# A change to a kernel

A Trainium2 kernel in Tile for eight cores. Each change is traced through the code before it is run; then its result is given, and at the end why.

## The inputs

From the reference program:

~~~python
kernel_name = 'mk_adj_preln_d4_adj_r2_f03cf6'
~~~

The reference program's inputs, by name, type and shape, before any split over the cores:

~~~text
x: bfloat16 [4096, 128]
adj: bfloat16 [4096, 4096]
L0_gnn_W: bfloat16 [128, 128]
L0_gnn_b: bfloat16 [128]
L1_gnn_W: bfloat16 [128, 128]
L1_gnn_b: bfloat16 [128]
L2_gnn_weight: bfloat16 [128, 128]
L2_gnn_a_l: bfloat16 [128]
L2_gnn_a_r: bfloat16 [128]
L2_gnn_b: bfloat16 [128]
L3_gnn_gat_W: bfloat16 [3, 128, 128]
L3_gnn_gat_a: bfloat16 [3, 256, 1]
L3_gnn_edge_Wih: bfloat16 [384, 128]
L3_gnn_edge_Whh: bfloat16 [384, 128]
L3_gnn_edge_bih: bfloat16 [384]
L3_gnn_edge_bhh: bfloat16 [384]
L3_gnn_node_Wih: bfloat16 [384, 128]
L3_gnn_node_Whh: bfloat16 [384, 128]
L3_gnn_node_bih: bfloat16 [384]
L3_gnn_node_bhh: bfloat16 [384]
~~~

## The kernel

This version passes the check below. Parts that the changes do not touch are left out, as marked.

~~~python
from concourse import mybir
import concourse.bass as bass
from concourse.kernels.custom_comms.mesh import tile_mesh_allgather_device
A8 = ("core_a", "core_b", "hbm")
BF = mybir.dt.bfloat16
F32 = mybir.dt.float32
I32 = mybir.dt.int32
OP = mybir.AluOpType
AF = mybir.ActivationFunctionType
AX = mybir.AxisListType
G8 = [list(range(8))]
BIG = 2.0 ** 100
SIZES = [3, 3, 3, 2, 3, 3, 3, 2, 3, 3, 2, 2]
STAGE = 3
def input_shard_spec():
    return {"x": (A8, None), "adj": (A8, None)}
def units():
    out, u = [], 0
    for s in SIZES:
        out.append([(u + k, k) for k in range(s)])
        u += s
    return out
def kernel(tc, ins, outs):
    nc = tc.nc
    out = outs[0]
    V, S, P, T = nc.vector, nc.scalar, nc.gpsimd, nc.tensor
    UN = units()
    ET = mybir.EngineType
    with tc.sbuf_pool(name="sb", bufs=1) as sb, tc.psum_pool(name="ps", bufs=1) as pp, \
            tc.manual_schedule(engines={ET.PE, ET.Activation, ET.DVE, ET.SP, ET.Pool}):
        def pA(shape=(128, 512), dtype=F32):
            return pp.tile(list(shape), dtype, tag="A", bufs=4, name="A")
        def pB():
            return pp.tile([128, 2, 512], F32, tag="B", bufs=2, name="B")
        def st(shape, dtype, name, tag=None, bufs=1):
            if tag is None:
                return sb.tile(list(shape), dtype, name=name)
            return sb.tile(list(shape), dtype, tag=tag, bufs=bufs, name=name)
        def mm(o, l, r, start, stop):
            T.matmul(o, l, r, start=start, stop=stop, skip_group_check=True)
        def allgather(dst, src):
            tile_mesh_allgather_device(tc, dst, src, "R p f -> S p R f", replica_groups=G8)
        S.preload_act_table_set("natural_log_exp_and_others")
# ... lines 44 to 46 left out
        adj_src = ins["adj"][:, :].rearrange("(p t) j -> p t j", t=4)
        wn = st((128, 2, 128), BF, "wn")
        nc.scalar.dma_start(out=wn[:, 0, :], in_=ins["L0_gnn_W"][:, :])
        b0 = st((128, 128), BF, "b0")
        nc.scalar.dma_start(out=b0[:], in_=ins["L0_gnn_b"][:].partition_broadcast(128))
        for t in range(4):
            for h in range(2):
                nc.sync.dma_start(
                    out=adj[:, t, h * 2048:(h + 1) * 2048], in_=adj_src[:, t, h * 2048:(h + 1) * 2048])
        nc.sync.dma_start(out=wn[:, 1, :], in_=ins["L1_gnn_W"][:, :])
        ident = st((128, 128), BF, "ident")
        idf = st((128, 128), F32, "idf")
        ones = st((128, 128), BF, "ones")
# ... lines 60 to 63 left out
        V.memset(ones[:], 1.0)
        P.affine_select(out=ident[:], in_=ones[:], pattern=[[-1, 128]], base=0, channel_multiplier=1,
                        compare_op=OP.is_equal, fill=0.0)
        V.memset(onesf[:], 1.0)
        P.affine_select(out=noti[:], in_=ones[:], pattern=[[-1, 128]], base=0, channel_multiplier=1,
                        compare_op=OP.not_equal, fill=0.0)
        P.affine_select(out=idf[:], in_=onesf[:], pattern=[[-1, 128]], base=0, channel_multiplier=1,
                        compare_op=OP.is_equal, fill=0.0)
        P.affine_select(out=tri[:], in_=ones[:], pattern=[[1, 128]], base=0, channel_multiplier=-1,
                        compare_op=OP.is_gt, fill=0.0)
        P.iota(iota[:], pattern=[[1, 128]], base=0, channel_multiplier=0, allow_small_or_imprecise_dtypes=True)
        eps = st((128, 1), F32, "eps")
        V.memset(eps[:], 1e-5)
        zero4 = st((128, 4), BF, "zero4")
        V.memset(zero4[:], 0.0)
# ... lines 79 to 83 left out
        def ln_pair(xs, p, u, rstd):
            for q in range(2):
                V.bn_stats(bst[:, 2 * p + q, :], xs[:, 2 * p + q, :])
            for q in range(2):
                V.bn_aggr(mv[:, 2 * p + q, :], bst[:, 2 * p + q, :])
            sl = slice(2 * p, 2 * p + 2)
            S.activation(out=lnv[:, sl], in_=mv[:, sl, 1], func=AF.Ln, bias=eps[:, 0:1])
            S.activation(out=rstd[:, sl], in_=lnv[:, sl], func=AF.Exp, scale=-0.5)
            for q in range(2):
                V.tensor_scalar(out=u[:, q, :], in0=xs[:, 2 * p + q, :], scalar1=mv[:, 2 * p + q, 0:1], scalar2=0.0,
                                op0=OP.subtract, op1=OP.max)
        def transposed_pair(u, dtype=BF, copy=None):
            ps = pA((128, 2, 128), dtype)
            for q in range(2):
                T.transpose(ps[:, q, :], u[:, q, :], (ident if dtype == BF else idf)[:])
            uT = st((128, 2, 128), dtype, "uT", tag="uT" + ("" if dtype == BF else "f"), bufs=2)
            (copy or S.copy)(uT[:], ps[:])
            return uT
        rs0 = st((128, 4), F32, "rs0")
        sup0 = st((128, 4, 128), F32, "sup0", tag="x2k", bufs=2)
        psw = pA((128, 128), BF)
        T.transpose(psw[:], wn[:, 0, :], ident[:])
# ... lines 106 to 130 left out
        def pass_unit(lhs_t, s, c, table, F, start, stop):
            mm(acc(lhs_t)[:, 0:F], adjT[:, s, c, lhs_t * 128:(lhs_t + 1) * 128], table[:, 0:F], start, stop)
        def chunk(t, h, on_dve=False):
            src = adj[:, t, h * 2048:(h + 1) * 2048]
            if on_dve:
# ... lines 136 to 145 left out
        def degree(t):
            V.scalar_tensor_tensor(out=deg[:, t, 0:1], in0=rsum[:, t, 0:1], scalar=1.0, in1=rsum[:, t, 1:2],
                                   op0=OP.add, op1=OP.add)
            V.tensor_scalar(out=deg[:, t, 1:2], in0=deg[:, t, 0:1], scalar1=1e-30, scalar2=None, op0=OP.max)
        def degree2(t):
            S.activation(out=deg[:, t, 2:3], in_=deg[:, t, 1:2], func=AF.Ln)
            S.activation(out=deg[:, t, 2:3], in_=deg[:, t, 2:3], func=AF.Exp, scale=-0.5)
        def payload0(t):
            V.scalar_tensor_tensor(out=dis[:, t:t + 1], in0=deg[:, t, 0:1], scalar=0.0, in1=deg[:, t, 2:3],
                                   op0=OP.is_gt, op1=OP.mult)
            V.tensor_scalar(out=pay0[:, t, 0:128], in0=sup0[:, t, :], scalar1=dis[:, t:t + 1], scalar2=None, op0=OP.mult)
            V.tensor_copy(pay0[:, t, 128:129], dis[:, t:t + 1])
        def send0(k):
            lo, n = [(0, 2), (2, 1), (3, 1)][k]
            allgather(full0[k][:].rearrange("p r t f -> p r (t f)"), pay0[:, lo:lo + n, :].rearrange("p t f -> p (t f)"))
        def diag0(t):
            mm(acc(t)[:, 0:129], ident[:], pay0[:, t, 0:129], True, False)
        def pass0(ss, ts, stop=False):
            for t in ts:
                for s in ss:
                    for c in range(8):
                        pass_unit(t, s, c, f0(s, c), 129, False, stop and s == ss[-1] and c == 7)
        chunk(0, 0)
        ps = pA((128, 4, 128))
# ... lines 170 to 207 left out
        dg = st((128, 4), F32, "dg")
# ... lines 209 to 222 left out
        gw = st((128, 3, 128), BF, "gw")
# ... lines 224 to 227 left out
        gru_n = st((128, 4, 3, 128), BF, "gru_n")
        brow = st((2, 2, 512), BF, "brow")
# ... lines 230 to 255 left out
        V.tensor_tensor(out=w2l[:], in0=w4[:], in1=w2[:, 128:132], op=OP.subtract)
# ... lines 257 to 263 left out
        V.tensor_scalar(out=d1[:, :, 0], in0=dg[:], scalar1=1.0, scalar2=None, op0=OP.add)
        V.tensor_copy(d1h[:], d1[:, :, 0])
        V.tensor_tensor(out=d1[:, :, 1], in0=d1[:, :, 0], in1=d1h[:], op=OP.subtract)
# ... lines 267 to 269 left out
        def stageA1(p):
            for t in (2 * p, 2 * p + 1):
                V.scalar_tensor_tensor(out=x1[:, t, :], in0=acc(t)[:, 0:128], scalar=dis[:, t:t + 1], in1=x[:, t, :],
                                       op0=OP.mult, op1=OP.add)
            us[p] = st((128, 2, 128), BF, "u", tag="u", bufs=2)
            ln_pair(x1, p, us[p], rs1)
        def stageC1(p):
            uT = transposed_pair(us[p])
            psl[p] = pA((128, 2, 128))
            for q in range(2):
                mm(psl[p][:, q, :], uT[:, q, :], wT[:, 1, :], q == 0, True)
        def stageB1(p):
            for q in range(2):
                t = 2 * p + q
                V.tensor_scalar(out=pay1[:, t, :], in0=psl[p][:, q, :], scalar1=rs1[:, t:t + 1], scalar2=dis[:, t:t + 1],
                                op0=OP.mult, op1=OP.mult)
            allgather(full1[p][:].rearrange("p r t f -> p r (t f)"),
                      pay1[:, 2 * p:2 * p + 2, :].rearrange("p t f -> p (t f)"))
# ... lines 288 to 290 left out
        def flags(g):
            for k in range(3):
                if k >= SIZES[g]:
                    mm(psf[:, g, k, :], ident[:], zero4[:], False, True)
                    continue
                u = UN[g][k][0]
                s, c = u // 8, u % 8
                for t in range(4):
                    mm(psf[:, g, k, t:t + 1], adj4[:, t, c * 128:(c + 1) * 128, s], ones[:, 0:1], first[0], True)
                    first[0] = False
# ... lines 301 to 332 left out
        def pass1(t, s):
            for c in range(8):
                pass_unit(t, s, c, f1(s, c), 128, False, s == 3 and c == 7)
# ... lines 336 to 341 left out
        V.tensor_scalar(out=flag[:], in0=psf, scalar1=0.0, scalar2=None, op0=OP.is_gt)
        fl1 = st((128, 12, 3), BF, "fl1")
        V.tensor_reduce(out=fl1[:], in_=flag[:], axis=AX.X, op=OP.max)
# ... lines 345 to 347 left out
        V.tensor_tensor(out=prev1[:, :, 2], in0=fl1[:, :, 0], in1=fl1[:, :, 1], op=OP.add)
# ... lines 349 to 356 left out
        V.tensor_reduce(out=mean[:], in_=mvs[:, :, 0], axis=AX.X, op=OP.add)
        V.tensor_scalar(out=mean[:], in0=mean[:], scalar1=0.125, scalar2=None, op0=OP.mult)
        dm = st((128, 8), F32, "dm")
        V.tensor_scalar(out=dm[:], in0=mvs[:, :, 0], scalar1=mean[:, 0:1], scalar2=None, op0=OP.subtract)
        V.tensor_tensor(out=dm[:], in0=dm[:], in1=dm[:], op=OP.mult)
        V.tensor_tensor(out=dm[:], in0=dm[:], in1=mvs[:, :, 1], op=OP.add)
        var = st((128, 1), F32, "var")
        V.tensor_reduce(out=var[:], in_=dm[:], axis=AX.X, op=OP.add)
        V.tensor_scalar(out=var[:], in0=var[:], scalar1=512.0 / 4095.0, scalar2=1e-38, op0=OP.mult, op1=OP.max)
        S.activation(out=var[:], in_=var[:], func=AF.Ln)
        S.activation(out=var[:], in_=var[:], func=AF.Exp, scale=0.5)
        V.tensor_scalar(out=var[:], in0=var[:], scalar1=1e-6, scalar2=None, op0=OP.add)
# ... lines 369 to 371 left out
        V.tensor_scalar(out=dgm[:, 0, :], in0=idf[:], scalar1=mean[:, 0:1], scalar2=rstd[:, 0:1], op0=OP.mult, op1=OP.mult)
        V.tensor_scalar(out=dgm[:, 1, :], in0=idf[:], scalar1=rstd[:, 0:1], scalar2=None, op0=OP.mult)
        pos1 = st((128, 12, 3), F32, "pos1")
        V.scalar_tensor_tensor(out=pos1[:], in0=psp[:], scalar=1.0, in1=fl1[:], op0=OP.add, op1=OP.mult)
        V.tensor_scalar(out=pos1[:], in0=pos1[:], scalar1=-1.0, scalar2=None, op0=OP.add)
        npos1 = st((128, 12, 3), F32, "npos1")
        V.tensor_scalar(out=npos1[:], in0=pos1[:], scalar1=-1.0, scalar2=None, op0=OP.mult)
        oh = st((128, 32, 128), BF, "oh")
        def act_onehots(cols, dst):
            oab = st((128, 4, 128), BF, "oab", tag="oab", bufs=2)
            for k, c in enumerate(cols):
                S.activation(out=oab[:, k, :], in_=iota[:], func=AF.Abs, bias=c)
            S.activation(out=dst, in_=oab[:, 0:len(cols), :], func=AF.Relu, scale=-1.0, bias=1.0)
# ... lines 385 to 413 left out
        adjC1 = R1[:, 0:6144].rearrange("p (g i) -> p g i", g=12)
        mskC1 = R1[:, 6144:12288].rearrange("p (g i) -> p g i", g=12)
        def stageA2(p):
            for t in (2 * p, 2 * p + 1):
                V.scalar_tensor_tensor(out=x2[:, t, :], in0=acc(t)[:, 0:128], scalar=dis[:, t:t + 1], in1=mr_bc[:, 1, :],
                                       op0=OP.mult, op1=OP.mult)
            for t in (2 * p, 2 * p + 1):
                V.tensor_tensor(out=x2[:, t, :], in0=x2[:, t, :], in1=x1b[:, t, :], op=OP.add)
            us[p] = st((128, 2, 128), BF, "u", tag="u", bufs=2)
            ln_pair(x2, p, us[p], rs2)
        def stageC2(p):
            uT = transposed_pair(us[p])
            psl[p] = pA((128, 2, 132))
            for q in range(2):
                mm(psl[p][:, q, :], uT[:, q, :], w2[:], q == 0, False)
                mm(psl[p][:, q, 128:132], uT[:, q, :], w2l[:], False, True)
        def stageB2(p):
            for q in range(2):
                t = 2 * p + q
                S.activation(out=ex[:, t, :], in_=psl[p][:, q, 128:132], func=AF.Exp, scale=rs2[:, t:t + 1])
            for q in range(2):
                t = 2 * p + q
                V.tensor_scalar(out=pay2[:, t, 0:128], in0=psl[p][:, q, 0:128], scalar1=rs2[:, t:t + 1],
                                scalar2=ex[:, t, 2:3], op0=OP.mult, op1=OP.mult)
            V.tensor_copy(pay2[:, 2 * p:2 * p + 2, 128:130], ex[:, 2 * p:2 * p + 2, 2:4])
            allgather(full2[p][:].rearrange("p r t f -> p r (t f)"),
                      pay2[:, 2 * p:2 * p + 2, :].rearrange("p t f -> p (t f)"))
        def compact1(g):
            ps = pA()
            for u, k in UN[g]:
                mm(ps[:], oh[:, u, :], adjTu[:, u, :], k == 0, k == SIZES[g] - 1)
            S.copy(adjC1[:, g, :], ps[:])
        for t in range(2):
            pass1(t, 2)
            pass1(t, 3)
        ps2 = pA((128, 12, 4))
        for g in range(12):
            for u, k in UN[g]:
                mm(ps2[:, g, :], oh[:, u, :], flag[:, g, k, :], g == 0 and k == 0, k == SIZES[g] - 1)
        fl2 = st((128, 3, 4, 4), BF, "fl2")
        prev2 = st((128, 3, 4, 4), BF, "prev2")
# ... lines 455 to 457 left out
        V.tensor_tensor(out=prev2[:, :, 2, :], in0=prev2[:, :, 1, :], in1=fl2[:, :, 1, :], op=OP.add)
        V.tensor_tensor(out=prev2[:, :, 3, :], in0=prev2[:, :, 2, :], in1=fl2[:, :, 2, :], op=OP.add)
        pass1(2, 2)
        pass1(2, 3)
        psp2 = pA((128, 48))
        mm(psp2[:], tri[:], fl2[:].rearrange("p a b t -> p (a b t)"), True, False)
        mm(psp2[:], ones[:], prev2[:].rearrange("p a b t -> p (a b t)"), False, True)
        pass1(3, 2)
        pass1(3, 3)
        pos2 = st((128, 12, 4), F32, "pos2")
        npos2 = st((128, 12, 4), F32, "npos2")
        oh2 = st((128, 12, 4, 128), BF, "oh2", tag="oh2")
        def positions2():
            V.scalar_tensor_tensor(out=pos2[:].rearrange("p g t -> p (g t)"), in0=psp2[:], scalar=1.0,
                                   in1=fl2[:].rearrange("p a b t -> p (a b t)"), op0=OP.add, op1=OP.mult)
            V.tensor_scalar(out=pos2[:], in0=pos2[:], scalar1=-1.0, scalar2=None, op0=OP.add)
            V.tensor_scalar(out=npos2[:], in0=pos2[:], scalar1=-1.0, scalar2=None, op0=OP.mult)
        def onehots2(eng, t, gs):
            for g in gs:
                eng.tensor_scalar(out=oh2[:, g, t, :], in0=iota[:], scalar1=pos2[:, g, t:t + 1], scalar2=None, op0=OP.is_equal)
        stageA2(0)
        compact1(0)
# ... lines 480 to 493 left out
        V.tensor_tensor(out=wd[:], in0=ex[:, :, 0], in1=ex[:, :, 3], op=OP.max)
        V.scalar_tensor_tensor(out=wd[:], in0=dg[:], scalar=0.0, in1=wd[:], op0=OP.not_equal, op1=OP.mult)
        wdd = st((128, 4, 128), BF, "wdd")
        gd = st((128, 4, 128), BF, "gd")
        for t in range(4):
            V.tensor_scalar(out=gd[:, t, :], in0=ident[:], scalar1=ex[:, t, 0:1], scalar2=None, op0=OP.mult)
            V.tensor_scalar(out=wdd[:, t, :], in0=ident[:], scalar1=wd[:, t:t + 1], scalar2=None, op0=OP.mult)
        for g in range(5, 7):
            compact1(g)
        psg = pA()
        mm(psg[:], ones[:], gd[:].rearrange("p t f -> p (t f)"), True, True)
        S.copy(gbc[:], psg[:])
        x2b = st((128, 4, 128), F32, "x2b", tag="x2b")
        V.tensor_tensor(out=x2b[:], in0=x2[:], in1=alr[:, 2, :].unsqueeze(1).to_broadcast([128, 4, 128]), op=OP.add)
        ic = st((128, 4), F32, "ic")
        V.reciprocal(ic[:], ex[:, :, 1])
        V.tensor_scalar(out=ic[:], in0=ic[:], scalar1=1e-12, scalar2=None, op0=OP.mult)
        for g in range(7, 12):
            compact1(g)
        onehots2(V, 1, range(12))
        onehots2(V, 2, range(8))
        act_onehots([npos2[:, 8 + k, 2:3] for k in range(4)], oh2[:, 8:12, 2, :])
        adjC2 = st((128, 4, 3, 128), BF, "adjC2")
        mskC2 = st((128, 4, 3, 128), BF, "mskC2")
        def compact2(t):
            ps = pA((128, 3, 128))
            for G in range(3):
                for k in range(4):
                    g = 4 * G + k
                    mm(ps[:, G, :], oh2[:, g, t, :], adjC1[:, g, t * 128:(t + 1) * 128], G == 0 and k == 0, k == 3)
            S.copy(adjC2[:, t, :, :], ps[:])
            V.tensor_scalar(out=mskC2[:, t, :, :], in0=adjC2[:, t, :, :], scalar1=0.0, scalar2=None, op0=OP.is_gt)
        def gather1(table, F, dst):
            per = 512 // F
            for n, g0 in enumerate(range(0, 12, per)):
                gs = list(range(g0, min(g0 + per, 12)))
                ps = pA((128, len(gs), F))
                for g in gs:
                    for u, k in UN[g]:
                        mm(ps[:, g - g0, :], oh[:, u, :], table(u), g == g0 and k == 0, k == SIZES[g] - 1)
                (S.copy if n % 2 == 0 else V.tensor_copy)(dst[:, g0:g0 + len(gs), :], ps[:])
        R2 = st((128, 16384), BF, "R2", tag="adjT")
        hW = R2[:, 0:4608].rearrange("p (t g f) -> p t g f", t=4, g=3)
        hT2 = R2[:, 4608:6144].rearrange("p (g t f) -> p g t f", g=3, t=4)
        h1C = R2[:, 6144:7680].rearrange("p (g f) -> p g f", g=12)
        xb1 = R2[:, 7680:9240].rearrange("p (g f) -> p g f", g=12)
        for t in range(2):
            compact2(t)
        gather1(lambda u: f2(u), 130, xb1)
        for t in range(2, 4):
            compact2(t)
# ... lines 545 to 548 left out
        den = st((128, 4), F32, "den")
        accB = [pB(), pB()]
        for t in range(4):
            mm(acc(t)[:, 0:129], wdd[:, t, :], pay2[:, t, 0:129], True, False)
        def gather2(t):
            ps = pA((128, 3, 130))
            for G in range(3):
                for k in range(4):
                    g = 4 * G + k
                    mm(ps[:, G, :], oh2[:, g, t, :], xb1[:, g, :], G == 0 and k == 0, k == 3)
            V.tensor_copy(ik2[:, t, :], ps[:, :, 129])
            S.copy(xb2[:, t, :, :], ps[:])
            for G in range(3):
                V.scalar_tensor_tensor(out=W2[:, t, G, :], in0=gbc[:, t * 128:(t + 1) * 128], scalar=ik2[:, t, G:G + 1],
                                       in1=mskC2[:, t, G, :], op0=OP.max, op1=OP.mult)
        rs3 = st((128, 4), F32, "rs3")
        h3 = st((128, 4, 128), F32, "h3")
        u3 = st((128, 4, 128), F32, "u3", tag="x1")
        payq = st((128, 4, 6), BF, "payq")
        fullq = st((128, 8, 4, 6), BF, "fullq")
        psqs = {}
        def stageP3(t):
            for G in range(3):
                mm(acc(t)[:, 0:129], W2[:, t, G, :], xb2[:, t, G, 0:129], False, G == 2)
        def stageA3(p):
            sl = slice(2 * p, 2 * p + 2)
            V.tensor_tensor(out=den[:, sl], in0=accB[p][:, :, 128], in1=ic[:, sl], op=OP.max)
            V.reciprocal(den[:, sl], den[:, sl])
            for t in (2 * p, 2 * p + 1):
                V.scalar_tensor_tensor(out=x3[:, t, :], in0=acc(t)[:, 0:128], scalar=den[:, t:t + 1], in1=x2b[:, t, :],
                                       op0=OP.mult, op1=OP.add)
            ln_pair(x3, p, u3[:, sl, :], rs3)
        def stageC3(p):
            uT = transposed_pair(u3[:, 2 * p:2 * p + 2, :], F32)
            psqs[p] = pA((128, 2, 3))
            for q in range(2):
                mm(psqs[p][:, q, :], uT[:, q, :], wa[:, 2:5], q == 0, True)
        def stageB3(p):
            for part in range(2):
                for q in range(2):
                    t = 2 * p + q
                    if part == 0:
                        V.tensor_scalar(out=payq[:, t, 0:3], in0=psqs[p][:, q, :], scalar1=rs3[:, t:t + 1], scalar2=None,
                                        op0=OP.mult)
                    else:
                        V.scalar_tensor_tensor(out=payq[:, t, 3:6], in0=psqs[p][:, q, :], scalar=rs3[:, t:t + 1],
                                               in1=payq[:, t, 0:3], op0=OP.mult, op1=OP.subtract)
        gather2(0)
        gather2(1)
        stageP3(0)
        gather2(2)
        stageP3(1)
        gather2(3)
        stageA3(0)
        stageP3(2)
        stageP3(3)
        stageC3(0)
        stageA3(1)
        stageB3(0)
        stageC3(1)
        stageB3(1)
        allgather(fullq[:].rearrange("p r t f -> p r (t f)"), payq[:].rearrange("p t f -> p (t f)"))
        pay3 = st((128, 4, 128), BF, "pay3")
        for t in range(4):
            V.tensor_scalar(out=h3[:, t, :], in0=u3[:, t, :], scalar1=rs3[:, t:t + 1], scalar2=None, op0=OP.mult)
        S.copy(pay3[:], h3[:])
        full3 = [st((128, 8, 2, 128), BF, "full3", tag="full", bufs=4) for _ in range(2)]
        for k in range(2):
            allgather(full3[k][:].rearrange("p r t f -> p r (t f)"), pay3[:, 2 * k:2 * k + 2, :].rearrange("p t f -> p (t f)"))
        for a in range(2):
            V.tensor_scalar(out=mskC1[:, 6 * a:6 * a + 6, :], in0=adjC1[:, 6 * a:6 * a + 6, :], scalar1=0.0, scalar2=None, op0=OP.is_gt)
        gru = st((128, 4, 3, 128), BF, "gru")
        for k in range(4):
            ps = pA((128, 3, 128), BF)
            for g in range(3):
                T.transpose(ps[:, g, :], gru_n[:, k, g, :], ident[:])
            S.copy(gru[:, k, :, :], ps[:])
            if k % 2 == 1:
                P.tensor_scalar(out=gru[:, k, 2, :], in0=gru[:, k, 2, :], scalar1=0.5, scalar2=None, op0=OP.mult)
        P.tensor_scalar(out=brow[:, :, 384:512], in0=brow[:, :, 384:512], scalar1=0.5, scalar2=None, op0=OP.mult)
        adjR = st((128, 4, 384), BF, "adjR")
        negR = st((128, 4, 384), BF, "negR")
        for t in range(4):
            ps = pA((128, 384), BF)
            for G in range(3):
                T.transpose(ps[:, G * 128:(G + 1) * 128], adjC2[:, t, G, :], ident[:])
            S.copy(adjR[:, t, :], ps[:])
        V.tensor_scalar(out=negR[:], in0=adjR[:], scalar1=0.0, scalar2=-BIG, op0=OP.is_le, op1=OP.mult)
        sel = st((6, 3, 128), BF, "sel")
        for h in range(3):
            V.tensor_tensor(out=sel[:, h, :], in0=ident[0:6, h:h + 1].to_broadcast([6, 128]),
                            in1=ident[0:6, h + 3:h + 4].to_broadcast([6, 128]), op=OP.add)
        ps = pA((128, 512), BF)
        for t in range(4):
            T.transpose(ps[:, t * 128:(t + 1) * 128], pay3[:, t, :], ident[:])
        h3T = st((128, 512), BF, "h3T")
        S.copy(h3T[:], ps[:])
        q1 = st((128, 12, 6), BF, "q1")
        gather1(lambda u: fullq[:, u % 8, u // 8, :], 6, q1)
        pse = pA((128, 4, 6))
        for t in range(4):
            for g in range(12):
                mm(pse[:, t, :], mskC1[:, g, t * 128:(t + 1) * 128], q1[:, g, :], t == 0 and g == 0, g == 11)
        ee = st((128, 4, 3), F32, "ee")
        V.tensor_reduce(out=ee[:], in_=pse[:].rearrange("p t (k h) -> p t h k", k=2), axis=AX.X, op=OP.add)
        el = st((128, 4, 3), F32, "el")
        V.scalar_tensor_tensor(out=el[:], in0=ee[:], scalar=0.2, in1=ee[:], op0=OP.mult, op1=OP.max)
        paye = st((128, 4, 6), BF, "paye")
        V.tensor_copy(paye[:, :, 0:3], el[:])
        V.tensor_tensor(out=paye[:, :, 3:6], in0=el[:], in1=paye[:, :, 0:3], op=OP.subtract)
        fulle = st((128, 8, 4, 6), BF, "fulle")
        allgather(fulle[:].rearrange("p r t f -> p r (t f)"), paye[:].rearrange("p t f -> p (t f)"))
        f3 = lambda u: full3[u // 16][:, u % 8, (u // 8) % 2, :]
        gather1(f3, 128, h1C)
        e1 = st((128, 12, 6), BF, "e1")
        gather1(lambda u: fulle[:, u % 8, u // 8, :], 6, e1)
        eT = st((6, 4, 384), BF, "eT")
        for G in range(3):
            ps = pA((6, 4, 128))
            for k in range(4):
                g = 4 * G + k
                mm(ps[:], e1[:, g, :], oh2[:, g, :, :], k == 0, k == 3)
            (S.copy if G != 1 else V.tensor_copy)(eT[:, :, G * 128:(G + 1) * 128], ps[:])
        Xs, E, WT = {}, {}, {}
        negm = st((128, 12), F32, "negm")
        Z = st((128, 12), F32, "Z")
        esp = pA()
        def scores(n):
            tp, h = n // 3, n % 3
            X = Xs[n] = pB()
            for q in range(2):
                t = 2 * tp + q
                mm(X[:, q, 0:384], ident[:], negR[:, t, :], True, False)
                mm(X[:, q, 0:384], sel[:, h, :], eT[:, t, :], False, True)
        def soft(n):
            X = Xs[n]
            V.tensor_reduce(out=negm[:, 2 * n:2 * n + 2], in_=X[:, :, 0:384], axis=AX.X, op=OP.max, negate=True)
            Et = E[n] = st((128, 2, 384), BF, "Et", tag="Et", bufs=3)
            for q in range(2):
                S.activation(out=Et[:, q, :], in_=X[:, q, 0:384], func=AF.Exp, bias=negm[:, 2 * n + q:2 * n + q + 1],
                             accum_out=Z[:, 2 * n + q:2 * n + q + 1])
        def weigh(n):
            tp = n // 3
            V.reciprocal(Z[:, 2 * n:2 * n + 2], Z[:, 2 * n:2 * n + 2])
            W = st((128, 2, 384), BF, "W", tag="W", bufs=2)
            for q in range(2):
                V.scalar_tensor_tensor(out=W[:, q, :], in0=E[n][:, q, :], scalar=Z[:, 2 * n + q:2 * n + q + 1],
                                       in1=adjR[:, 2 * tp + q, :], op0=OP.mult, op1=OP.mult)
            ps = pA((128, 2, 3, 128), BF)
            for q in range(2):
                for G in range(3):
                    T.transpose(ps[:, q, G, :], W[:, q, G * 128:(G + 1) * 128], ident[:])
            Wt = WT[n] = st((128, 2, 3, 128), BF, "Wt", tag="Wt", bufs=2)
            S.copy(Wt[:], ps[:])
        def combine(n):
            tp, h = n // 3, n % 3
            for q in range(2):
                t = 2 * tp + q
                for G in range(3):
                    mm(esp[:, t * 128:(t + 1) * 128], hW[:, t, G, h * 128:(h + 1) * 128], WT[n][:, q, G, :],
                       n == 0 and q == 0 and G == 0, h == 2 and G == 2)
        def features(G):
            ps = pA((128, 4, 128))
            for k in range(4):
                g = 4 * G + k
                mm(ps[:], h1C[:, g, :], oh2[:, g, :, :], k == 0, k == 3)
            (V.tensor_copy if G == 1 else S.copy)(hT2[:, G, :, :], ps[:])
        def project(t):
            for G in range(3):
                ps = pA((128, 384))
                mm(ps[:], hT2[:, G, t, :], gw[:].rearrange("p h o -> p (h o)"), True, True)
                if (t + G) % 2 == 0:
                    S.activation(out=hW[:, t, G, :], in_=ps[:], func=AF.Copy, scale=1.0 / 3.0)
                else:
                    V.tensor_scalar(out=hW[:, t, G, :], in0=ps[:], scalar1=1.0 / 3.0, scalar2=None, op0=OP.mult)
        grf = gru[:].rearrange("p k g o -> p k (g o)")
        supT = st((128, 512), BF, "supT")
        esT = st((128, 512), BF, "esT")
        dgf = st((128, 4), F32, "dgf")
        V.tensor_scalar(out=dgf[:], in0=dg[:], scalar1=0.5, scalar2=None, op0=OP.mult)
        xe = st((128, 4, 128), F32, "xe", tag="x2k", bufs=2)
        xo = st((128, 4, 128), BF, "xo")
        fullo = [st((128, 8, 256), BF, "fullo", tag="full", bufs=4) for _ in range(2)]
        def support():
            ps = pA()
            for g in range(12):
                mm(ps[:], h1C[:, g, :], adjC1[:, g, :], g == 0, g == 11)
            S.copy(supT[:], ps[:])
        def cell_mm(o, k, inT, t):
            sl = slice(t * 128, (t + 1) * 128)
            mm(o, ones[0:2, :], brow[:, k, :], True, False)
            mm(o[:, 0:256], h3T[:, sl], grf[:, 2 * k + 1, 0:256], False, False)
            mm(o[:, 384:512], h3T[:, sl], grf[:, 2 * k + 1, 256:384], False, False)
            mm(o[:, 0:384], inT[:, sl], grf[:, 2 * k, :], False, True)
        def bc(cols, p):
            return cols[:, 2 * p:2 * p + 2].unsqueeze(2).to_broadcast([128, 2, 128])
        cell = {}
        def pair(name):
            return st((128, 2, 128), F32, name, tag=name)
        def edge1(p):
            rz = st((128, 2, 256), F32, "rze", tag="rze")
            ib = st((128, 2, 256), F32, "ibe", tag="ibe")
            for q in range(2):
                ps = pA()
                cell_mm(ps[:], 0, supT, 2 * p + q)
                S.activation(out=rz[:, q, :], in_=ps[:, 0:256], func=AF.Tanh, scale=0.5)
                S.copy(ib[:, q, :], ps[:, 256:512])
            nn, w = pair("nne"), pair("we")
            P.tensor_tensor(out=nn[:], in0=rz[:, :, 0:128], in1=ib[:, :, 128:256], op=OP.mult)
            P.tensor_tensor(out=nn[:], in0=nn[:], in1=ib[:, :, 128:256], op=OP.add)
            P.tensor_tensor(out=nn[:], in0=nn[:], in1=ib[:, :, 0:128], op=OP.add)
            for q in range(2):
                t = 2 * p + q
                P.tensor_scalar(out=rz[:, q, 128:256], in0=rz[:, q, 128:256], scalar1=1.0, scalar2=dgf[:, t:t + 1],
                                op0=OP.add, op1=OP.mult)
            P.tensor_tensor(out=w[:], in0=rz[:, :, 128:256], in1=h3[:, 2 * p:2 * p + 2, :], op=OP.mult)
            P.tensor_tensor(out=w[:], in0=w[:], in1=x3[:, 2 * p:2 * p + 2, :], op=OP.add)
            cell[0, p] = (rz, nn, w)
        def edge2(p):
            rz, nn, w = cell[0, p]
            S.activation(out=nn[:], in_=nn[:], func=AF.Tanh)
            P.tensor_tensor(out=rz[:, :, 0:128], in0=bc(dg, p), in1=rz[:, :, 128:256], op=OP.subtract)
            P.tensor_tensor(out=nn[:], in0=rz[:, :, 0:128], in1=nn[:], op=OP.mult)
            P.tensor_tensor(out=xe[:, 2 * p:2 * p + 2, :], in0=w[:], in1=nn[:], op=OP.add)
        def node1(p):
            (S.copy if p == 0 else V.tensor_copy)(esT[:, p * 256:p * 256 + 256], esp[:, p * 256:p * 256 + 256])
            ps = pB()
            rz = st((128, 2, 256), F32, "rzn", tag="rzn")
            for q in range(2):
                cell_mm(ps[:, q, :], 1, esT, 2 * p + q)
            S.activation(out=rz[:], in_=ps[:, :, 0:256], func=AF.Tanh, scale=0.5)
            nn, w = pair("nnn"), pair("wn")
            V.scalar_tensor_tensor(out=nn[:], in0=rz[:, :, 0:128], scalar=1.0, in1=ps[:, :, 384:512], op0=OP.add, op1=OP.mult)
            V.tensor_tensor(out=nn[:], in0=nn[:], in1=ps[:, :, 256:384], op=OP.add)
            S.activation(out=nn[:], in_=nn[:], func=AF.Tanh)
            V.scalar_tensor_tensor(out=rz[:, :, 128:256], in0=rz[:, :, 128:256], scalar=1.0, in1=bc(dgf, p), op0=OP.add, op1=OP.mult)
            V.tensor_tensor(out=w[:], in0=rz[:, :, 128:256], in1=h3[:, 2 * p:2 * p + 2, :], op=OP.mult)
            V.tensor_tensor(out=w[:], in0=w[:], in1=xe[:, 2 * p:2 * p + 2, :], op=OP.add)
            V.tensor_tensor(out=rz[:, :, 0:128], in0=bc(dg, p), in1=rz[:, :, 128:256], op=OP.subtract)
            V.tensor_tensor(out=nn[:], in0=rz[:, :, 0:128], in1=nn[:], op=OP.mult)
            V.tensor_tensor(out=xo[:, 2 * p:2 * p + 2, :], in0=w[:], in1=nn[:], op=OP.add)
            allgather(fullo[p][:], xo[:, 2 * p:2 * p + 2, :].rearrange("p t f -> p (t f)"))
            nc.sync.dma_start(
                out=out[:, :].rearrange("(r p t) f -> p r t f", r=8, p=128)[:, :, 2 * p:2 * p + 2, :],
                in_=fullo[p][:].rearrange("p r (t f) -> p r t f", t=2))
        scores(0)
        scores(1)
        soft(0)
        for G in range(3):
            features(G)
        soft(1)
        project(0)
        project(1)
        weigh(0)
        scores(2)
        soft(2)
        support()
        weigh(1)
        combine(0)
        scores(3)
        soft(3)
        edge1(0)
        combine(1)
        weigh(2)
        scores(4)
        soft(4)
        project(2)
        project(3)
        combine(2)
        edge2(0)
        weigh(3)
        edge1(1)
        node1(0)
        scores(5)
        soft(5)
        combine(3)
        weigh(4)
        combine(4)
        edge2(1)
        weigh(5)
        combine(5)
        node1(1)
~~~

## The check

Each version is built for the chip and then run in the instruction-level simulator with its race detector on. The run must end, and the outputs must be finite and agree with the reference within bounds. A version can fail by a data race, a semaphore race, a deadlock, NaN or inf, wrong values, a read of memory that it has not written, or a refusal by the build. The simulator fills memory that was never written with NaN and refuses most reads of bytes that still belong to an earlier tile. Tile gives a tile its slot at its first write; tiles of one tag take their slots in the order in which the code first writes them, while other ready work may be reordered; a deadlock over slots is found when the kernel is built.

## Change 1, to the kernel above

~~~diff
--- before.py
+++ after.py
@@ -11,7 +11,6 @@
 G8 = [list(range(8))]
 BIG = 2.0 ** 100
 SIZES = [3, 3, 3, 2, 3, 3, 3, 2, 3, 3, 2, 2]
-STAGE = 3
 def input_shard_spec():
     return {"x": (A8, None), "adj": (A8, None)}
 def units():
@@ -513,6 +512,14 @@
         onehots2(V, 1, range(12))
         onehots2(V, 2, range(8))
         act_onehots([npos2[:, 8 + k, 2:3] for k in range(4)], oh2[:, 8:12, 2, :])
+        for a in range(2):
+            V.tensor_scalar(out=mskC1[:, 6 * a:6 * a + 6, :], in0=adjC1[:, 6 * a:6 * a + 6, :], scalar1=0.0, scalar2=None,
+                            op0=OP.is_gt)
+        sel = st((36, 6, 3), BF, "sel")
+        id36 = ident[0:36, 0:36].rearrange("p (a k h) -> p a k h", a=6, k=2)
+        V.tensor_tensor(out=sel[:], in0=id36[:, :, 0, :], in1=id36[:, :, 1, :], op=OP.add)
+        dgf = st((128, 4), F32, "dgf")
+        V.tensor_scalar(out=dgf[:], in0=dg[:], scalar1=0.5, scalar2=None, op0=OP.mult)
         adjC2 = st((128, 4, 3, 128), BF, "adjC2")
         mskC2 = st((128, 4, 3, 128), BF, "mskC2")
         def compact2(t):
@@ -533,8 +540,9 @@
                         mm(ps[:, g - g0, :], oh[:, u, :], table(u), g == g0 and k == 0, k == SIZES[g] - 1)
                 (S.copy if n % 2 == 0 else V.tensor_copy)(dst[:, g0:g0 + len(gs), :], ps[:])
         R2 = st((128, 16384), BF, "R2", tag="adjT")
-        hW = R2[:, 0:4608].rearrange("p (t g f) -> p t g f", t=4, g=3)
-        hT2 = R2[:, 4608:6144].rearrange("p (g t f) -> p g t f", g=3, t=4)
+        h2 = R2[:, 0:1536].rearrange("p (t g f) -> p t g f", t=4, g=3)
+        AT = R2[:, 1536:3072].rearrange("p (a h i) -> p a h i", a=2, h=3)
+        dzn = R2[:, 3072:3584].rearrange("p (a q i) -> p a q i", a=2, q=2)
         h1C = R2[:, 6144:7680].rearrange("p (g f) -> p g f", g=12)
         xb1 = R2[:, 7680:9240].rearrange("p (g f) -> p g f", g=12)
         for t in range(2):
@@ -593,55 +601,63 @@
                     else:
                         V.scalar_tensor_tensor(out=payq[:, t, 3:6], in0=psqs[p][:, q, :], scalar=rs3[:, t:t + 1],
                                                in1=payq[:, t, 0:3], op0=OP.mult, op1=OP.subtract)
+        gru = st((128, 4, 3, 128), BF, "gru")
+        adjR = st((128, 4, 384), BF, "adjR")
+        negR = st((128, 4, 384), BF, "negR")
+        h3T = st((128, 512), BF, "h3T")
+        pay3 = st((128, 4, 128), BF, "pay3")
+        full3 = [st((128, 8, 2, 128), BF, "full3", tag="full", bufs=4) for _ in range(2)]
+        def gru_weights(k):
+            ps = pA((128, 3, 128), BF)
+            for g in range(3):
+                T.transpose(ps[:, g, :], gru_n[:, k, g, :], ident[:])
+            S.copy(gru[:, k, :, :], ps[:])
+        def row_major(t):
+            ps = pA((128, 384), BF)
+            for G in range(3):
+                T.transpose(ps[:, G * 128:(G + 1) * 128], adjC2[:, t, G, :], ident[:])
+            S.copy(adjR[:, t, :], ps[:])
+        def send3(p):
+            for t in (2 * p, 2 * p + 1):
+                S.activation(out=pay3[:, t, :], in_=u3[:, t, :], func=AF.Copy, scale=rs3[:, t:t + 1])
+        def gather3(p):
+            allgather(full3[p][:].rearrange("p r t f -> p r (t f)"), pay3[:, 2 * p:2 * p + 2, :].rearrange("p t f -> p (t f)"))
         gather2(0)
         gather2(1)
         stageP3(0)
         gather2(2)
         stageP3(1)
         gather2(3)
-        stageA3(0)
+        gru_weights(0)
         stageP3(2)
         stageP3(3)
+        gru_weights(1)
+        stageA3(0)
+        send3(0)
+        gather3(0)
         stageC3(0)
+        row_major(0)
+        row_major(1)
         stageA3(1)
+        send3(1)
         stageB3(0)
         stageC3(1)
+        gru_weights(2)
         stageB3(1)
         allgather(fullq[:].rearrange("p r t f -> p r (t f)"), payq[:].rearrange("p t f -> p (t f)"))
-        pay3 = st((128, 4, 128), BF, "pay3")
-        for t in range(4):
-            V.tensor_scalar(out=h3[:, t, :], in0=u3[:, t, :], scalar1=rs3[:, t:t + 1], scalar2=None, op0=OP.mult)
-        S.copy(pay3[:], h3[:])
-        full3 = [st((128, 8, 2, 128), BF, "full3", tag="full", bufs=4) for _ in range(2)]
-        for k in range(2):
-            allgather(full3[k][:].rearrange("p r t f -> p r (t f)"), pay3[:, 2 * k:2 * k + 2, :].rearrange("p t f -> p (t f)"))
-        for a in range(2):
-            V.tensor_scalar(out=mskC1[:, 6 * a:6 * a + 6, :], in0=adjC1[:, 6 * a:6 * a + 6, :], scalar1=0.0, scalar2=None, op0=OP.is_gt)
-        gru = st((128, 4, 3, 128), BF, "gru")
-        for k in range(4):
-            ps = pA((128, 3, 128), BF)
-            for g in range(3):
-                T.transpose(ps[:, g, :], gru_n[:, k, g, :], ident[:])
-            S.copy(gru[:, k, :, :], ps[:])
-            if k % 2 == 1:
-                P.tensor_scalar(out=gru[:, k, 2, :], in0=gru[:, k, 2, :], scalar1=0.5, scalar2=None, op0=OP.mult)
-        P.tensor_scalar(out=brow[:, :, 384:512], in0=brow[:, :, 384:512], scalar1=0.5, scalar2=None, op0=OP.mult)
-        adjR = st((128, 4, 384), BF, "adjR")
-        negR = st((128, 4, 384), BF, "negR")
-        for t in range(4):
-            ps = pA((128, 384), BF)
-            for G in range(3):
-                T.transpose(ps[:, G * 128:(G + 1) * 128], adjC2[:, t, G, :], ident[:])
-            S.copy(adjR[:, t, :], ps[:])
+        gather3(1)
+        tiny = st((128, 1), F32, "tiny")
+        S.activation(out=tiny[:], in_=eps[:], func=AF.Tanh)
+        gru_weights(3)
+        row_major(2)
+        row_major(3)
+        for k in (1, 3):
+            V.tensor_scalar(out=gru[:, k, 2, :], in0=gru[:, k, 2, :], scalar1=0.5, scalar2=None, op0=OP.mult)
+        V.tensor_scalar(out=brow[:, :, 384:512], in0=brow[:, :, 384:512], scalar1=0.5, scalar2=None, op0=OP.mult)
         V.tensor_scalar(out=negR[:], in0=adjR[:], scalar1=0.0, scalar2=-BIG, op0=OP.is_le, op1=OP.mult)
-        sel = st((6, 3, 128), BF, "sel")
-        for h in range(3):
-            V.tensor_tensor(out=sel[:, h, :], in0=ident[0:6, h:h + 1].to_broadcast([6, 128]),
-                            in1=ident[0:6, h + 3:h + 4].to_broadcast([6, 128]), op=OP.add)
         ps = pA((128, 512), BF)
         for t in range(4):
             T.transpose(ps[:, t * 128:(t + 1) * 128], pay3[:, t, :], ident[:])
-        h3T = st((128, 512), BF, "h3T")
         S.copy(h3T[:], ps[:])
         q1 = st((128, 12, 6), BF, "q1")
         gather1(lambda u: fullq[:, u % 8, u // 8, :], 6, q1)
@@ -658,28 +674,51 @@
         V.tensor_tensor(out=paye[:, :, 3:6], in0=el[:], in1=paye[:, :, 0:3], op=OP.subtract)
         fulle = st((128, 8, 4, 6), BF, "fulle")
         allgather(fulle[:].rearrange("p r t f -> p r (t f)"), paye[:].rearrange("p t f -> p (t f)"))
-        f3 = lambda u: full3[u // 16][:, u % 8, (u // 8) % 2, :]
-        gather1(f3, 128, h1C)
-        e1 = st((128, 12, 6), BF, "e1")
-        gather1(lambda u: fulle[:, u % 8, u // 8, :], 6, e1)
-        eT = st((6, 4, 384), BF, "eT")
-        for G in range(3):
-            ps = pA((6, 4, 128))
-            for k in range(4):
-                g = 4 * G + k
-                mm(ps[:], e1[:, g, :], oh2[:, g, :, :], k == 0, k == 3)
-            (S.copy if G != 1 else V.tensor_copy)(eT[:, :, G * 128:(G + 1) * 128], ps[:])
-        Xs, E, WT = {}, {}, {}
+        for t in range(4):
+            P.tensor_scalar(out=h3[:, t, :], in0=u3[:, t, :], scalar1=rs3[:, t:t + 1], scalar2=None, op0=OP.mult)
+        Xs, E, WT, psT, psAT, eT = {}, {}, {}, {}, {}, {}
         negm = st((128, 12), F32, "negm")
         Z = st((128, 12), F32, "Z")
-        esp = pA()
+        e1 = st((128, 12, 6), BF, "e1")
+        grf = gru[:].rearrange("p k g o -> p k (g o)")
+        supT = st((128, 512), BF, "supT")
+        esT = st((128, 512), BF, "esT")
+        xe = st((128, 4, 128), F32, "xe", tag="x2k", bufs=2)
+        xo = st((128, 4, 128), BF, "xo")
+        fullo = [st((128, 8, 256), BF, "fullo", tag="full", bufs=4) for _ in range(2)]
+        f3 = lambda u: full3[u // 16][:, u % 8, (u // 8) % 2, :]
+        def features(t):
+            ps = pA((128, 3, 128))
+            for G in range(3):
+                for k in range(4):
+                    g = 4 * G + k
+                    mm(ps[:, G, :], oh2[:, g, t, :], h1C[:, g, :], G == 0 and k == 0, k == 3)
+            (S.copy if t % 2 == 0 else V.tensor_copy)(h2[:, t, :, :], ps[:])
+        e2s = {}
+        def escore(p):
+            ps = pA((128, 2, 3, 6))
+            for q in range(2):
+                for G in range(3):
+                    for k in range(4):
+                        g = 4 * G + k
+                        mm(ps[:, q, G, :], oh2[:, g, 2 * p + q, :], e1[:, g, :], q == 0 and G == 0 and k == 0, k == 3)
+            e2 = e2s[p] = st((128, 36), BF, "e2", tag="e2", bufs=2)
+            V.tensor_copy(e2[:], ps[:].rearrange("p q g f -> p (q g f)"))
+        def escore_t(p):
+            ps = pA((36, 128), BF)
+            T.transpose(ps[:], e2s[p][:], ident[:])
+            eT[p] = st((36, 128), BF, "eT", tag="eT", bufs=2)
+            V.tensor_copy(eT[p][:], ps[:])
+        def neg(n):
+            X = Xs[n] = pB()
+            for q in range(2):
+                mm(X[:, q, 0:384], ident[:], negR[:, 2 * (n // 3) + q, :], True, False)
         def scores(n):
-            tp, h = n // 3, n % 3
-            X = Xs[n] = pB()
-            for q in range(2):
-                t = 2 * tp + q
-                mm(X[:, q, 0:384], ident[:], negR[:, t, :], True, False)
-                mm(X[:, q, 0:384], sel[:, h, :], eT[:, t, :], False, True)
+            p, h = n // 3, n % 3
+            for q in range(2):
+                for G in range(3):
+                    mm(Xs[n][:, q, G * 128:(G + 1) * 128], sel[:, 3 * q + G, h:h + 1].to_broadcast([36, 128]), eT[p][:],
+                       False, G == 2)
         def soft(n):
             X = Xs[n]
             V.tensor_reduce(out=negm[:, 2 * n:2 * n + 2], in_=X[:, :, 0:384], axis=AX.X, op=OP.max, negate=True)
@@ -688,58 +727,48 @@
                 S.activation(out=Et[:, q, :], in_=X[:, q, 0:384], func=AF.Exp, bias=negm[:, 2 * n + q:2 * n + q + 1],
                              accum_out=Z[:, 2 * n + q:2 * n + q + 1])
         def weigh(n):
-            tp = n // 3
+            p = n // 3
             V.reciprocal(Z[:, 2 * n:2 * n + 2], Z[:, 2 * n:2 * n + 2])
             W = st((128, 2, 384), BF, "W", tag="W", bufs=2)
-            for q in range(2):
-                V.scalar_tensor_tensor(out=W[:, q, :], in0=E[n][:, q, :], scalar=Z[:, 2 * n + q:2 * n + q + 1],
-                                       in1=adjR[:, 2 * tp + q, :], op0=OP.mult, op1=OP.mult)
-            ps = pA((128, 2, 3, 128), BF)
-            for q in range(2):
+            V.tensor_tensor(out=W[:], in0=E[n][:], in1=adjR[:, 2 * p:2 * p + 2, :], op=OP.mult)
+            for q in range(2):
+                V.tensor_scalar(out=dzn[:, n % 2, q, :], in0=ident[:], scalar1=Z[:, 2 * n + q:2 * n + q + 1], scalar2=None,
+                                op0=OP.mult)
+            E[n] = W
+        def turn(n):
+            Wt = WT[n] = st((128, 2, 3, 128), BF, "Wt", tag="Wt", bufs=2)
+            for q in range(2):
+                ps = pA((128, 3, 128))
                 for G in range(3):
-                    T.transpose(ps[:, q, G, :], W[:, q, G * 128:(G + 1) * 128], ident[:])
-            Wt = WT[n] = st((128, 2, 3, 128), BF, "Wt", tag="Wt", bufs=2)
-            S.copy(Wt[:], ps[:])
+                    mm(ps[:, G, :], E[n][:, q, G * 128:(G + 1) * 128], dzn[:, n % 2, q, :], G == 0, True)
+                S.copy(Wt[:, q, :, :], ps[:])
         def combine(n):
-            tp, h = n // 3, n % 3
-            for q in range(2):
-                t = 2 * tp + q
+            p = n // 3
+            ps = psAT[n] = pA((128, 2, 128))
+            for q in range(2):
                 for G in range(3):
-                    mm(esp[:, t * 128:(t + 1) * 128], hW[:, t, G, h * 128:(h + 1) * 128], WT[n][:, q, G, :],
-                       n == 0 and q == 0 and G == 0, h == 2 and G == 2)
-        def features(G):
-            ps = pA((128, 4, 128))
-            for k in range(4):
-                g = 4 * G + k
-                mm(ps[:], h1C[:, g, :], oh2[:, g, :, :], k == 0, k == 3)
-            (V.tensor_copy if G == 1 else S.copy)(hT2[:, G, :, :], ps[:])
-        def project(t):
-            for G in range(3):
-                ps = pA((128, 384))
-                mm(ps[:], hT2[:, G, t, :], gw[:].rearrange("p h o -> p (h o)"), True, True)
-                if (t + G) % 2 == 0:
-                    S.activation(out=hW[:, t, G, :], in_=ps[:], func=AF.Copy, scale=1.0 / 3.0)
-                else:
-                    V.tensor_scalar(out=hW[:, t, G, :], in0=ps[:], scalar1=1.0 / 3.0, scalar2=None, op0=OP.mult)
-        grf = gru[:].rearrange("p k g o -> p k (g o)")
-        supT = st((128, 512), BF, "supT")
-        esT = st((128, 512), BF, "esT")
-        dgf = st((128, 4), F32, "dgf")
-        V.tensor_scalar(out=dgf[:], in0=dg[:], scalar1=0.5, scalar2=None, op0=OP.mult)
-        xe = st((128, 4, 128), F32, "xe", tag="x2k", bufs=2)
-        xo = st((128, 4, 128), BF, "xo")
-        fullo = [st((128, 8, 256), BF, "fullo", tag="full", bufs=4) for _ in range(2)]
+                    mm(ps[:, q, :], h2[:, 2 * p + q, G, :], WT[n][:, q, G, :], q == 0 and G == 0, G == 2)
+        def take(n):
+            V.tensor_scalar(out=AT[:, n // 3, n % 3, :], in0=psAT[n][:].rearrange("p q i -> p (q i)"), scalar1=1.0 / 3.0,
+                            scalar2=None, op0=OP.mult)
+        def project(p):
+            ps = pA((128, 256))
+            for h in range(3):
+                mm(ps[:], gw[:, h, :], AT[:, p, h, :], h == 0, h == 2)
+            (S.copy if p == 0 else V.tensor_copy)(esT[:, p * 256:p * 256 + 256], ps[:])
         def support():
             ps = pA()
-            for g in range(12):
-                mm(ps[:], h1C[:, g, :], adjC1[:, g, :], g == 0, g == 11)
+            for t in range(4):
+                for G in range(3):
+                    mm(ps[:, t * 128:(t + 1) * 128], h2[:, t, G, :], adjC2[:, t, G, :], t == 0 and G == 0, G == 2)
             S.copy(supT[:], ps[:])
-        def cell_mm(o, k, inT, t):
+        def cell_pre(o, k, t):
             sl = slice(t * 128, (t + 1) * 128)
             mm(o, ones[0:2, :], brow[:, k, :], True, False)
             mm(o[:, 0:256], h3T[:, sl], grf[:, 2 * k + 1, 0:256], False, False)
             mm(o[:, 384:512], h3T[:, sl], grf[:, 2 * k + 1, 256:384], False, False)
-            mm(o[:, 0:384], inT[:, sl], grf[:, 2 * k, :], False, True)
+        def cell_in(o, k, inT, t):
+            mm(o[:, 0:384], inT[:, t * 128:(t + 1) * 128], grf[:, 2 * k, :], False, True)
         def bc(cols, p):
             return cols[:, 2 * p:2 * p + 2].unsqueeze(2).to_broadcast([128, 2, 128])
         cell = {}
@@ -750,7 +779,8 @@
             ib = st((128, 2, 256), F32, "ibe", tag="ibe")
             for q in range(2):
                 ps = pA()
-                cell_mm(ps[:], 0, supT, 2 * p + q)
+                cell_pre(ps[:], 0, 2 * p + q)
+                cell_in(ps[:], 0, supT, 2 * p + q)
                 S.activation(out=rz[:, q, :], in_=ps[:, 0:256], func=AF.Tanh, scale=0.5)
                 S.copy(ib[:, q, :], ps[:, 256:512])
             nn, w = pair("nne"), pair("we")
@@ -770,61 +800,97 @@
             P.tensor_tensor(out=rz[:, :, 0:128], in0=bc(dg, p), in1=rz[:, :, 128:256], op=OP.subtract)
             P.tensor_tensor(out=nn[:], in0=rz[:, :, 0:128], in1=nn[:], op=OP.mult)
             P.tensor_tensor(out=xe[:, 2 * p:2 * p + 2, :], in0=w[:], in1=nn[:], op=OP.add)
-        def node1(p):
-            (S.copy if p == 0 else V.tensor_copy)(esT[:, p * 256:p * 256 + 256], esp[:, p * 256:p * 256 + 256])
-            ps = pB()
+        ncell = {}
+        def node_pre(p):
+            if p == 1:
+                ps = pB()
+                ncell[p] = [ps[:, q, :] for q in range(2)]
+            else:
+                ncell[p] = [pA()[:] for q in range(2)]
+            for q in range(2):
+                cell_pre(ncell[p][q], 1, 2 * p + q)
+        def node(p):
             rz = st((128, 2, 256), F32, "rzn", tag="rzn")
-            for q in range(2):
-                cell_mm(ps[:, q, :], 1, esT, 2 * p + q)
-            S.activation(out=rz[:], in_=ps[:, :, 0:256], func=AF.Tanh, scale=0.5)
             nn, w = pair("nnn"), pair("wn")
-            V.scalar_tensor_tensor(out=nn[:], in0=rz[:, :, 0:128], scalar=1.0, in1=ps[:, :, 384:512], op0=OP.add, op1=OP.mult)
-            V.tensor_tensor(out=nn[:], in0=nn[:], in1=ps[:, :, 256:384], op=OP.add)
+            for q in range(2):
+                cell_in(ncell[p][q], 1, esT, 2 * p + q)
+                S.activation(out=rz[:, q, :], in_=ncell[p][q][:, 0:256], func=AF.Tanh, scale=0.5)
+            for q in range(2):
+                V.scalar_tensor_tensor(out=nn[:, q, :], in0=rz[:, q, 0:128], scalar=1.0, in1=ncell[p][q][:, 384:512],
+                                       op0=OP.add, op1=OP.mult)
+            for q in range(2):
+                V.tensor_tensor(out=nn[:, q, :], in0=nn[:, q, :], in1=ncell[p][q][:, 256:384], op=OP.add)
             S.activation(out=nn[:], in_=nn[:], func=AF.Tanh)
             V.scalar_tensor_tensor(out=rz[:, :, 128:256], in0=rz[:, :, 128:256], scalar=1.0, in1=bc(dgf, p), op0=OP.add, op1=OP.mult)
             V.tensor_tensor(out=w[:], in0=rz[:, :, 128:256], in1=h3[:, 2 * p:2 * p + 2, :], op=OP.mult)
+            V.tensor_tensor(out=rz[:, :, 0:128], in0=bc(dg, p), in1=rz[:, :, 128:256], op=OP.subtract)
             V.tensor_tensor(out=w[:], in0=w[:], in1=xe[:, 2 * p:2 * p + 2, :], op=OP.add)
-            V.tensor_tensor(out=rz[:, :, 0:128], in0=bc(dg, p), in1=rz[:, :, 128:256], op=OP.subtract)
             V.tensor_tensor(out=nn[:], in0=rz[:, :, 0:128], in1=nn[:], op=OP.mult)
             V.tensor_tensor(out=xo[:, 2 * p:2 * p + 2, :], in0=w[:], in1=nn[:], op=OP.add)
             allgather(fullo[p][:], xo[:, 2 * p:2 * p + 2, :].rearrange("p t f -> p (t f)"))
             nc.sync.dma_start(
                 out=out[:, :].rearrange("(r p t) f -> p r t f", r=8, p=128)[:, :, 2 * p:2 * p + 2, :],
                 in_=fullo[p][:].rearrange("p r (t f) -> p r t f", t=2))
+        gather1(f3, 128, h1C)
+        gather1(lambda u: fulle[:, u % 8, u // 8, :], 6, e1)
+        features(0)
+        escore(0)
+        features(1)
+        escore_t(0)
+        neg(0)
+        neg(1)
         scores(0)
+        soft(0)
         scores(1)
-        soft(0)
-        for G in range(3):
-            features(G)
+        escore(1)
+        features(2)
+        features(3)
         soft(1)
-        project(0)
-        project(1)
+        support()
         weigh(0)
+        neg(2)
         scores(2)
+        turn(0)
+        escore_t(1)
         soft(2)
-        support()
+        combine(0)
+        edge1(0)
         weigh(1)
-        combine(0)
+        neg(3)
         scores(3)
+        turn(1)
         soft(3)
-        edge1(0)
+        take(0)
         combine(1)
         weigh(2)
+        neg(4)
         scores(4)
+        turn(2)
+        edge1(1)
+        edge2(0)
         soft(4)
-        project(2)
-        project(3)
+        take(1)
         combine(2)
-        edge2(0)
         weigh(3)
-        edge1(1)
-        node1(0)
+        neg(5)
         scores(5)
+        turn(3)
+        take(2)
         soft(5)
+        project(0)
         combine(3)
+        node_pre(0)
+        edge2(1)
         weigh(4)
+        turn(4)
+        node(0)
+        node_pre(1)
+        take(3)
+        weigh(5)
         combine(4)
-        edge2(1)
-        weigh(5)
+        turn(5)
+        take(4)
         combine(5)
-        node1(1)
+        take(5)
+        project(1)
+        node(1)
~~~

### Trace

1. Hunks in order.
- Drops `STAGE`.
- Moves `mskC1` and `dgf` earlier; new `sel` (36, 6, 3) from `id36`.
- R2 views: `hW`, `hT2` become `h2` 0:1536, `AT` 1536:3072, `dzn` 3072:3584.
- Hoists `gru`, `adjR`, `negR`, `h3T`, `pay3`, `full3`; `gru_weights`, `row_major`, `send3`, `gather3` are interleaved with layer 3, the first two using tag A.
- `tiny` added; `gru`/`brow` scaling goes from Pool to Vector; `h3` goes to Pool.
- `e1`/`eT` path becomes `escore`, `escore_t`; `neg` split from `scores` (tag B).
- `weigh`/`turn` use `dzn`; `combine`/`take`/`project` reordered algebraically; `esp` removed.
- `support` uses `h2`, `adjC2`; `cell_mm` split in two.
- `node1` becomes `node_pre` and `node`.
- New call order at the end, with `edge1(1)` moved ahead of `edge2(0)`.

2. `mskC1` early: are all 12 groups of `adjC1` written? `compact1` runs 0 up to 11, the last by `for g in range(7, 12)`, before the new lines. Lines 385 to 413, which declare R1, are left out; any other view of R1 is not visible.

3. `sel`: column of `id36` is a*6 + k*3 + h, so `sel[p, a, h]` is 1 at p = 6a+h and 6a+3+h. `e2` flattens (q, g, f) to 18q + 6G + f, with f = h for the high part and 3+h for the low part. For q=1, G=2, h=1: a=5, rows 31 and 34; `e2` holds them at 18+12+1 = 31 and 34. These match. The stationary operand is `to_broadcast([36, 128])`, a step of 0, K=36 from partition 0. The Trainium skill's range for the fast weight load's column step, -1,023 to 1,024, includes 0.

4. R2: `h2` holds 4*3*128 = 1536, `AT` 2*3*256 = 1536, `dzn` 2*2*128 = 512, ending at 3584, below `h1C` at 6144. No printed overlap. Lines 545 to 548 are left out.

5. Layer 3 interleave: does `send3(0)` read written bytes? `stageA3(0)` writes `u3[:, 0:2]` and `rs3[:, 0:2]` through `ln_pair` just before. `gather3(0)` follows both activations. `row_major(0)` reads `adjC2`, written by `compact2`. Tag A: `psqs[0]` stays live from `stageC3(0)` to `stageB3(0)`; meanwhile the two `row_major` tiles come and go with their `S.copy`. Two or three of four slots, no block.

6. `neg`/`scores`: each q has its own bank of the B tile (512 fp32). `neg` starts with True over 384 columns, setting the written bits; `scores` adds 128 columns at a time with False. Correct accumulation. B slots: `neg(0)`, `neg(1)` take two; `neg(2)` comes after `soft(0)`, which frees the first. `neg(5)` comes after `soft(3)`; `node_pre(1)` after `soft(4)` and `soft(5)`.

7. Values. `turn` gives W[i, j]*Z[i] in [j, i] form, through `dzn`; G=1, 2 have start False in a bank whose bits G=0 cleared, so they overwrite. `combine` gives [f, i], `project` sums `gw[:, h, :]` over h with 1/3 already in `take`; this equals the old projection before combination. Z is rounded to bf16 in `dzn`, a small relative error. `support` over `h2` and `adjC2` equals the sum over `h1C` and `adjC1`, since compaction drops rows outside each tile's nonzeros.

8. Tag A around `node_pre(0)`: live are `psAT[3]` (until `take(3)`, after `node(0)`) and two `ncell` tiles, three of four. `turn(4)` q=0 takes the fourth; q=1 can take it again after `S.copy(Wt[:, 0, :, :], ps[:])`, which does not depend on anything later. Slots come from a free pool, so this is tight but moves. A strict rotation would fail here, yet nothing printed says rotation.

9. The reordered edge cell. Does anything of `edge1(0)` remain live when `edge1(1)` begins? `rz = st((128, 2, 256), F32, "rze", tag="rze")` takes the default `bufs=1`; `ib` likewise; `pair` is `st((128, 2, 128), F32, name, tag=name)`, so `nne` and `we` have one slot each. `cell[0, p] = (rz, nn, w)` passes them to `edge2(p)`, which reads `rz[:, :, 128:256]`, `nn` and `w`, and also writes `nn` and `rz[:, :, 0:128]`. The old order was `edge2(0)`, `weigh(3)`, `edge1(1)`: released before reuse. The new order is
`turn(2)`, `edge1(1)`, `edge2(0)`.

10. By hand on the slot `rze`, one buffer. Trip p=0: `S.activation(out=rz[:, q, :], ...)` writes it first; its last accesses are `edge2(0)`'s Pool ops `rz[:, :, 0:128] = dg - rz[:, :, 128:256]` and the multiply that reads `rz[:, :, 0:128]`. Trip p=1: the first write of the new `rze` is `edge1(1)`'s activation on Activation; it needs the release, hence those Pool ops. The second of them reads `nn` after `S.activation(out=nn[:], in_=nn[:], func=AF.Tanh)` of `edge2(0)`, which stands on Activation after `edge1(1)`'s activation. So the activation waits on Pool, and Pool waits on an activation queued behind it.

11. Could the scheduler reorder it away? The kernel is inside `tc.manual_schedule(engines={ET.PE, ET.Activation, ET.DVE, ET.SP, ET.Pool})`, naming all engines that occur, so each engine follows the code. The Trainium skill describes the ScalarE, VectorE and GpSimdE queues as strict FIFO. Pool has its own cycle: `edge1(1)`'s `P.tensor_tensor(out=nn[:], ...)` into the single `nne` slot waits for `edge2(0)`'s last read of the old `nn`, which is on Pool after it. Tiles of a tag also take slots in code order. No path escapes.

12. Remaining places. `rzn`, `nnn` and tag `wn` in `node` are also single, but `node(0)` ends entirely before `node(1)` begins. `xe` and `dgf` are written before `node(0)` reads them. `tiny` is written and never read, harmless.

13. Weighing: values, shapes and PSUM groups close on the printed lines. The tight A slots of step 8 are only a possibility. The fault of steps 9 to 11 is certain on every schedule: the one-slot tiles of `edge1(0)` are still needed by `edge2(0)` when `edge1(1)` asks for them on the same engines' queues. The forecast is a deadlock over slots, found when the kernel is built.

Verdict before the run: it deadlocks (chance of passing: 3 in 100).

### Result

The version deadlocked.

~~~text
concourse.bass_interp.DeadlockException: Deadlock detected!
Tile rze_2109 (needed by I-2116, InstActivation from kernel.py::784) is waiting for a slot of tag 'rze' (without tag= or offset=, a tile's tag is its name) of pool 'sb' (bufs=1); all of that tag's slots are held by rze_2022.
Tile A_2180 (needed by I-2181, InstMatmult from kernel.py::39) is waiting for a slot of tag 'A' (without tag= or offset=, a tile's tag is its name) of pool 'ps' (bufs=4); all of that tag's slots are held by A_2111, A_2118, A_2165, A_2170.
If the tiles on a line above must be live at the same time, raise bufs= for their tag or give some of them another tag.
Core 0, ins I-2117, InstTensorCopy from kernel.py::785 deadlocked waiting for instruction I-2116, InstActivation from kernel.py::784 to start in instruction I-2117
Core 0, ins I-2123, InstActivation from kernel.py::784 deadlocked waiting for instruction I-2117, InstTensorCopy from kernel.py::785 to start in instruction I-2123
Core 0, ins I-2124, InstTensorCopy from kernel.py::785 deadlocked waiting for instruction I-2123, InstActivation from kernel.py::784 to start in instruction I-2124
Core 0, ins I-2127, InstTensorTensor from kernel.py::787 deadlocked waiting for instruction I-2117, InstTensorCopy from kernel.py::785 to complete in instruction I-2127
Core 0, ins I-2127, InstTensorTensor from kernel.py::787 deadlocked waiting for instruction I-2123, InstActivation from kernel.py::784 to complete in instruction I-2127
Core 0, ins I-2127, InstTensorTensor from kernel.py::787 deadlocked waiting for instruction I-2116, InstActivation from kernel.py::784 to complete in instruction I-2127
Core 0, ins I-2127, InstTensorTensor from kernel.py::787 deadlocked waiting for instruction I-2124, InstTensorCopy from kernel.py::785 to complete in instruction I-2127
Core 0, ins I-2128, InstTensorTensor from kernel.py::788 deadlocked waiting for instruction I-2117, InstTensorCopy from kernel.py::785 to complete in instruction I-2128
[cut]
~~~

## Trying a fix

Steps 9 to 11 found it: rze_2022 is the tile of `edge1(0)`, and rze_2109 with I-2116 the first activation of `edge1(1)`. A_2180, the tile of `project(0)`, waits only in consequence. Calling `edge2(0)` first releases all four one-slot tiles without more buffers.

~~~diff
--- before.py
+++ after.py
@@ -867,6 +867,6 @@
         scores(4)
         turn(2)
+        edge2(0)
         edge1(1)
-        edge2(0)
         soft(4)
         take(1)
~~~

`edge2(0)` now makes the last reads of `rze`, `nne` and `we` before `edge1(1)` writes their successors, so every release stands earlier in the code. Recounting tag A gives at most four live tiles, reached in `turn(4)` beside `psAT[3]` and both cell tiles; each of its tiles is freed by its own copy. Tags B, Et, W, Wt and full also close. No space is added. The untested values and `dzn` rounding are the remaining risk. Chance of passing: 86 in 100.

The patched version passed the check.

The pass confirms that calling `edge2(0)` first closes the slot cycle, and that the tag A line was only a consequence. It gives up starting `edge1(1)` ahead of `edge2(0)`, nothing else of the change. "releases all four one-slot tiles" is false: `edge2` never touches `ibe`, whose readers all stand in `edge1(0)`. The patch cures the fault; it was not run on a chip. The change's other hunks passed together, none tested alone.

## Why change 1 failed

The last use of a one-slot tile must not wait, through queue order or data, for the next tile's first write, which itself waits for the release after that use. Here the last uses of the old `rze` are on Pool, and one needs the Tanh of `edge2(0)`, which stands on Activation behind the new tile's first write. The rule comes from the code and the slot rule, and the message bears it out. Before the change, `edge2(0)` stood before `edge1(1)`, and that call order alone protected `rze`, `nne` and `we`, which `cell[0, p]` carries from one half to the other.

On a chip. The build stops while the instructions are being ordered, so no program exists and nothing reaches a chip.

The trace in hindsight. Steps 9 and 10 decided it, with the right tile, the right slot and the right queue order; step 11 adds Pool's second ring, which the message does not separate out.

Step 2 rested partly on unseen lines: `compact1(1)` to `compact1(4)` are not printed. Step 11 reads program order out of `manual_schedule`; that was an inference, and the result agrees with it.

Step 8 named a tight tag A around `turn(4)`, which the patched version also has, so its pass settles that doubt. The message's tag 'A' line concerns an earlier point in the code than step 8. The values of steps 3 and 7 agreed with the reference within bounds in that same pass. Step 13 counts too many tiles: `ibe` is a one-slot tile of `edge1(0)` too, but `edge2(0)` does not need it.

To carry over. When a change reorders calls of a two-part function whose halves share tiles, count the slots of each shared tag. With n slots, and unless a trip in between frees its slot first, the last uses in the second half of one trip must not wait, on any queue or through data, for the first write n trips later. With `bufs=1` that is the next trip, and calling the second half before it is a simple way to keep the rule.
